# A change to a kernel

A Trainium2 kernel in raw Bass. Each change is traced through the code before it is run; then its result is given, and at the end why.

## The inputs

From the reference program:

~~~python
kernel_name = 'mk_gnn_ffn_d2_gnn_r8_4d6b20'
~~~

The reference program's inputs, by name, type and shape:

~~~text
x: float32 [1250, 512]
src: int32 [21250]
dst: int32 [21250]
L0_gnn_W: float32 [512, 512]
L0_gnn_b: float32 [512]
L0_gnn_gamma: float32 [512]
L0_gnn_beta: float32 [512]
L0_ffn_Wq: float32 [512, 1024]
L0_ffn_bq: float32 [1024]
L0_ffn_keys: float32 [8, 2, 256, 64]
L0_ffn_w_down: float32 [65536, 512]
L0_ffn_w_up: float32 [65536, 512]
L1_gnn_W: float32 [512, 512]
L1_gnn_b: float32 [512]
L1_ffn_W: float32 [8, 512, 512]
~~~

## The kernel

This version passes the check below. Parts that the changes do not touch are left out, as marked.

~~~python
from contextlib import ExitStack
import numpy as np
import concourse.bass as bass
from concourse import mybir
F32 = mybir.dt.float32
F16 = mybir.dt.float16
I32 = mybir.dt.int32
I16 = mybir.dt.int16
U32 = mybir.dt.uint32
ALU = mybir.AluOpType
ACT = mybir.ActivationFunctionType
AX = mybir.AxisListType
P = 128
N = 1250
D = 512
E = 21250
NT = -(-N // P)
NPAD = NT * P
LAST = N - (NT - 1) * P
FT = D // P
H = 8
NK = 256
HK = H * 8
EPS = 1e-5
SPAN = 2 * P
NS = -(-E // SPAN)
TAIL = E - (NS - 1) * SPAN
# ... lines 28 to 30 left out
EVEN = (NS - 1) // 16 * 16
LAST_EVEN = LAST // 16 * 16
WIN = 32
NW = NPAD // WIN
CODES = NT * WIN
FIXED = 2
KEYS = 2 * (NS + FIXED)
BLOCK = 44
TABLE = 4 * BLOCK
CHUNKS = [(0, 512), (512, 512), (1024, N - 1024)]
SPANS = [(0, 256), (256, 256), (512, 256), (768, 256), (1024, N - 1024)]
PARTS = [(c0, n, o) for c0, n in SPANS for o in range(FT)]
EARLY = (len(SPANS) - 1) * FT
# ... lines 44 to 50 stand in the diff
DEGREES = [(0, 512, 20), (512, 512, 36), (1024, NPAD - 1024, NW)]
FOUR_BANKS = 10
GS = 2
SHARES = 2
NG = HK // GS
RING = 10
SPARE = P - LAST
HELD = -(-LAST // SPARE)
WIDTH = -(-HK // (HELD + 1))
# ... lines 60 to 68 left out
MOST = (NPAD + BINS * (P - 1)) // P
# ... lines 70 to 75 left out
CLEARS = -(-PLACES * ROW // NPAD)
WIDE = [(0, 512), (512, 512), (1024, NPAD - 1024)]
NU = NT
class Places:
    def __init__(self, y_stats, y_inv, y_norm, y_copy, y_keep, queries, q_lag, scores, s_lag, m_lag, sums):
# ... lines 81 to 88 left out
        self.match, self.rows, self.index, self.exps, self.softmax = sums + 4, sums + 5, sums + 6, sums + 5, sums + 11
# ... lines 90 to 94 left out
FINAL.codes, FINAL.match, FINAL.rows, FINAL.index = 15, 16, 16, 17
# ... lines 96 to 102 left out
class AfterTile:
    def __init__(self, i):
        self.add, self.flip, self.stats, self.root, self.copy, self.inv = (9, 10, 10, 11, 12, 14) if i < NT - 1 else (8, 9, 9, 10, 11, 12)
# ... lines 106 to 126 left out
    at = q % 2 * 1024 + s * 512
# ... lines 128 to 132 left out
def lay_out(nc, ctx, k):
    def sb(name, cols, dt=F32, rows=P):
        return ctx.enter_context(nc.sbuf_tensor(name, [rows, cols], dt))
    k.AT = sb("AT", NT * NPAD)
    k.x = sb("x", NT * D)
    k.big = sb("big", 16 * 1024)
    k.outT = sb("outT", FT * NPAD)
# ... lines 140 to 155 left out
    k.w0 = k.big[:, 12800:14848]
    k.dinvB = k.big[:, 14848:16128]
    k.ones = k.big[:, 16128:16256]
    k.ei = k.big[0:NS, 0:2 * SPAN].bitcast(I32)
    k.ef = k.big[0:NS, 2 * SPAN:4 * SPAN]
    k.code = k.big[0:NS, 4 * SPAN:6 * SPAN]
    k.ov = k.big[0:NS, 3072:3072 + 4 * NW]
    k.em = k.outT[0:NS, 0:2 * SPAN].bitcast(I32)
    k.emf = k.outT[0:NS, 2 * SPAN:4 * SPAN]
# ... lines 165 to 168 left out
    def spare(at, n, rows=P):
        return k.big[0:rows, 11520 + at:11520 + at + n]
# ... lines 171 to 175 left out
    k.thr32 = spare(660, NW)
    k.thr32i = spare(700, NW).bitcast(I32)
    k.pairs = spare(740, NW, 1).bitcast(I32)
    k.hs = spare(780, NW)
    k.bnd = spare(820, NW // 2, 1).bitcast(I32)
    k.move = spare(860, 7 * WIN)
    k.mask = spare(1084, 4)
    k.table = k.front[:, :].bitcast(F16).rearrange("p (s c) -> p s c", c=TABLE)
    def kept_clear(j, n):
        return k.AT[:, j * NPAD + 2 * WIN:j * NPAD + 2 * WIN + n]
# ... lines 186 to 191 stand in the diff
    k.wq = k.qk[:, 0:4096]
    k.keys = k.qk[:, 4096:6144]
    k.takes = k.wq[:, 0:P]
    k.hosts = k.wq[:, P:(1 + HELD) * P].rearrange("p (h c) -> p h c", c=P)
    k.both = k.wq[:, (1 + HELD) * P:(1 + 2 * HELD) * P].rearrange("p (h c) -> p h c", c=P)
    k.routes = k.wq[:, (1 + 2 * HELD) * P:(1 + 3 * HELD) * P]
    k.g = [k.gt[:, :], k.h1bc[:, 0:D], k.h1bc[:, D:2 * D]]
    k.agg1 = k.outT
    k.w1_all = k.AT[:, 10496:10496 + FT * D]
    k.w1 = [k.w1_all[:, f * D:(f + 1) * D] for f in range(FT)]
    k.share = k.AT[:, 10496 + FT * D:10496 + FT * D + P]
    k.zx = [k.AT[:, t * ROW:(t + 1) * ROW] for t in range(NT)]
    k.zxv = k.AT[:, 0:NT * ROW].rearrange("p (t c) -> p t c", c=ROW)
    k.upper = k.y[:, 0:P]
    k.ones1 = k.y[:, P:2 * P]
    k.xb = [k.x[:, r * NPAD:r * NPAD + ROW] for r in range(XR)]
    k.zT = [k.yT, k.gt]
    k.zn = [k.h1bc[:, 0:D], k.h1bc[:, D:2 * D]]
    k.ident = sb("ident", P)
    k.eps = sb("eps", 1)
    k.thr = sb("thr", NT)
    k.thri = sb("thri", NT, I32)
    k.qcol = sb("qcol", 2, rows=NS)
    k.qcoli = sb("qcoli", 1, I32, rows=NS)
    k.iota8 = sb("iota8", 8)
    k.iota8h = sb("iota8h", 8, F16)
    k.iota8i = sb("iota8i", 8, I32)
    k.bins = sb("bins", BINS - 1)
    k.par = sb("par", 4 * FT + H)
    k.mm = sb("mm", 2, rows=NS)
# ... lines 222 to 227 stand in the diff
    k.deg = sb("deg", 3 * NT)
    k.dsq = sb("dsq", 3 * NT)
    k.dri = sb("dri", 3 * NT)
    k.comb = sb("comb", NT)
    k.bst = sb("bst", FT * len(SPANS) * 6)
    k.bmv = sb("bmv", 2 * FT)
    k.bsd = sb("bsd", FT)
    k.bsc = sb("bsc", 2 * FT)
# ... lines 236 to 287 left out
    k.at = piece(832, SLOTS)
# ... lines 289 to 293 left out
    k.banks = banks = [k.acc[s][:, b * 512:(b + 1) * 512] for s in range(2) for b in range(3)]
    k.TK = [k.tr[0][:, :], k.tr[1][:, :]]
    k.YT = banks[1]
    k.G = [banks[0], banks[2]]
    k.ZB = banks[0:2]
    k.RK = banks[4:6]
    k.Q = banks[1]
    k.S = k.acc[1][:, 0:1024].rearrange("p (c n) -> p c n", c=2)
    k.slot = [k.big[:, s * 1024:(s + 1) * 1024] for s in range(16)]
    k.slot += [k.AT[:, NT * NPAD // 2 + s * 1024:NT * NPAD // 2 + (s + 1) * 1024] for s in range(RING * GS - 16)]
    k.few = k.AT[:, 0:NT * NPAD // 2].bitcast(I16)
    k.few0 = k.wide[:, 0:NPAD // 2].bitcast(I16)
    k.Y = [banks[2], banks[5]]
    k.O = [k.tr[0][:, :], k.tr[1][:, :]]
    k.Yh = [banks[3], banks[4], banks[5], banks[1]]
    k.RT = banks[1]
    k.F = [k.tr[0][:, :], banks[2], banks[0], banks[3], banks[1], k.tr[1][:, :]]
    k.gather_psum = banks[1][:, 0:OWN]
    k.weight_psum = banks[1][:, 128:128 + OWN]
    k.early = [k.tr[0][:, :], k.tr[1][:, :], banks[2], banks[0]]
    k.S1 = [banks[0][:, 0:NK], banks[5][:, 0:NK]]
def program(nc, x_d, xt_d, src_d, dst_d, w0t_d, par_d, wq_d, keys_d, wdu_d, w1_d, b1_d, we_d, out_d):
    k = Net()
    with ExitStack() as ctx:
        k.nc = nc
        lay_out(nc, ctx, k)
        def sem(name):
            return ctx.enter_context(nc.semaphore(name))
# ... lines 322 to 329 left out
        k.x_in = sem("x_in")
        k.xt_in = [sem(f"xt_in{c}") for c in range(len(CHUNKS))]
        k.w_in = sem("w_in")
# ... lines 333 to 340 left out
        k.wsum_psum = sem("wsum_psum")
        k.wmean_ready = sem("wmean_ready")
        k.wc_dve = sem("wc_dve")
        k.hist_ready = sem("hist_ready")
        k.hist_psum = sem("hist_psum")
        k.hs_ready = sem("hs_ready")
        k.indeg_psum = sem("indeg_psum")
        k.table_ready = sem("table_ready")
        k.coef_ready = sem("coef_ready")
        k.xw_psum = sem("xw_psum")
        k.xw_kept = sem("xw_kept")
        k.xw_ready = sem("xw_ready")
# ... lines 353 to 358 stand in the diff
        k.lowT_ready = sem("lowT_ready")
        k.row_ready = sem("row_ready")
        k.bounds_ready = sem("bounds_ready")
        k.fixed_ready = sem("fixed_ready")
        k.looped_ready = sem("looped_ready")
        k.looped_used = sem("looped_used")
        k.acc_ready = sem("acc_ready")
        k.at_done = sem("at_done")
        k.degs_ready = sem("degs_ready")
# ... lines 368 to 469 left out
def sync_program(sp, k):
    sp.wait_ge(k.edges_pre, 1)
    full, even = (NS - 1) * SPAN, EVEN * SPAN
# ... lines 473 to 475 left out
    for c, d in enumerate((k.dst_d, k.src_d)):
        cols = slice(c * SPAN, (c + 1) * SPAN)
        sp.dma_start(k.ei[EVEN:NS - 1, cols], d[even:full].rearrange("(q n) -> q n", n=SPAN)).then_inc(k.edges_in, 16)
        sp.dma_start(k.ei[NS - 1:NS, c * SPAN:c * SPAN + TAIL],
                     d[full:E].rearrange("(q n) -> q n", q=1)).then_inc(k.edges_in, 16)
    sp.dma_start(k.w0.rearrange("p (f n) -> p f n", n=D),
                 k.w0t_d.rearrange("(f p) n -> p f n", p=P)).then_inc(k.w_in, 16)
    xT, xt_d = k.xT.rearrange("p (f n) -> p f n", n=NPAD), k.xt_d.rearrange("(f p) n -> p f n", p=P)
# ... lines 484 to 486 left out
    sp.dma_start(k.x[:, 0:(NT - 1) * D].rearrange("p (t d) -> p t d", d=D),
                 k.x_d[0:(NT - 1) * P, :].rearrange("(t p) d -> p t d", p=P)).then_inc(k.x_in, 16)
    sp.dma_start(k.x[0:LAST_EVEN, (NT - 1) * D:NT * D], k.x_d[(NT - 1) * P:(NT - 1) * P + LAST_EVEN, :]).then_inc(k.x_in, 16)
    sp.dma_start(k.x[LAST_EVEN:LAST, (NT - 1) * D:NT * D], k.x_d[(NT - 1) * P + LAST_EVEN:N, :]).then_inc(k.x_in, 16)
# ... lines 491 to 493 left out
    for c0 in range(0, PLACES * ROW, NPAD):
        n = min(NPAD, PLACES * ROW - c0)
        sp.dma_start(zeros[:, c0:c0 + n], k.stage[:, 0:n]).then_inc(k.cleared, 16)
    sp.wait_ge(k.acc_ready, NW)
# ... lines 498 to 515 left out
        at = place(r)
# ... lines 517 to 535 left out
def pool_program(pool, k):
    pool.memset(k.ei, NO_NODE).then_inc(k.edges_pre, 1)
    pool.iota(k.iotai, pattern=[[1, CODES]], base=0, channel_multiplier=0).then_inc(k.iota_made, 1)
    pool.iota(k.thr32i, pattern=[[WIN, NW]], base=0, channel_multiplier=0)
    pool.iota(k.qcoli[:, :], pattern=[[0, 1]], base=0, channel_multiplier=1)
    pool.memset(k.ident[:, :], 0.0)
    pool.memset(k.move, 1.0)
    pool.memset(k.ones, 1.0)
# ... lines 544 to 550 left out
    pool.affine_select(out=k.ident[:, :], in_=k.ident[:, :], compare_op=ALU.not_equal, fill=1.0, base=0,
# ... lines 552 to 562 left out
    pool.memset(k.key[:, 2 * NS:KEYS], NOWHERE)
    for codes in (k.hi16, k.lo16, k.src16):
        pool.memset(codes[:, 2 * NS:TABLE], float(P))
    pool.memset(k.xT.rearrange("p (f n) -> p f n", n=NPAD)[:, :, N:NPAD], 0.0)
    pool.tensor_scalar(k.bins[:, :], k.iota8[:, 0:BINS - 1], 0.5, -1.5, ALU.mult, ALU.add)
# ... lines 568 to 570 left out
    for t in range(NT):
        pool.tensor_scalar(k.dg[:, t * P:(t + 1) * P], k.ident[:, :], k.dri[:, t:t + 1], None, ALU.mult)
    pool.drain().then_inc(k.dg_ready, 1)
    def loops(t):
        return k.AT[:, t * NPAD + t * P:t * NPAD + (t + 1) * P]
    for t in range(NT):
        pool.wait_ge(k.at_done, (t + 1) * (P // WIN))
        pool.tensor_tensor(loops(t), loops(t), k.ident[:, :], ALU.add).then_inc(k.loops_done, 1)
    pool.wait_ge(k.sums_done, 1)
    for t in range(NT):
# ... lines 581 to 584 left out
        pool.tensor_tensor(loops(t), loops(t), k.ident[:, :], ALU.subtract)
        pool.drain()
        pool.tensor_copy(k.few[:, t * NPAD:(t + 1) * NPAD] if t else k.few0, k.AT[:, t * NPAD:(t + 1) * NPAD])
        pool.drain()
    pool.tensor_copy(k.few[:, 0:NPAD], k.few0)
# ... lines 590 to 637 left out
    pool.tensor_scalar(k.zxv[:, :, D + 2:ROW], k.ids.unsqueeze(2), -1.0, ID0, ALU.mult, ALU.add)
# ... lines 639 to 667 left out
def words_of(eng, k, w):
    _, words = k.nc.values_load_multi_w_load_instructions(k.bnd[0:1, w // 2:(w + BATCH) // 2], engines=[eng.engine],
                                                          min_val=0, max_val=(1 << 4 * BITS) - 1)
    return words
def rows_of(eng, words, w, first):
    word, at, most = words[w % BATCH // 2], w % 2 * 2 * BITS, (1 << BITS) - 1
    low = eng.snap((word >> at) & most)
    end = eng.snap(((word >> (at + BITS)) & most) + 1 + first)
    return low, eng.snap(low - first), end
def count_bank(k, w):
    return (k.banks[0], k.banks[1], k.tr[0], k.tr[1])[w % 4] if w >= FOUR_BANKS else k.banks[w % 2]
def column(eng, k, value, most):
    return k.nc.s_assert_within(eng.snap(value), 0, most,
                                skip_runtime_bounds_check_because="low <= row < NS, the looped row at most FIXED after it")
def XW_BANK(k, t):
    return k.banks[(3, 4, 5, 2)[t % 4]]
def act_program(act, k):
    copy = ACT.Copy
    act.wait_ge(k.iota_made, 1)
    act.activation(k.iota, k.iotai, copy)
    act.activation(k.iotaX, k.iotai[:, 0:P].unsqueeze(2).to_broadcast([P, P, BLOCK]), copy).then_inc(k.iota_ready, 1)
    def codes_of(table, bank):
        return act.activation(table[:, 0:2 * NS].rearrange("p (q b) -> p b q", b=2),
                              bank[:, 0:2 * NS].rearrange("p (b q) -> p b q", b=2), copy).then_inc(k.edgeT_done, 1)
    act.wait_ge(k.edgeT_ready, 1)
    codes_of(k.src16, k.banks[4])
# ... lines 694 to 696 left out
    codes_of(k.key, k.banks[5])
    act.wait_ge(k.wsum_psum, 1)
    act.activation(k.wmean, k.banks[2], copy, scale=1.0 / D).then_inc(k.wmean_ready, 1)
    def keep_counts(w):
        at = k.AT[:, :].rearrange("p (j c) -> p j c", c=NPAD)
        act.wait_ge(k.acc_ready, w + 1)
        act.activation(at[:, :, w * WIN:(w + 1) * WIN], count_bank(k, w)[:, 0:CODES].rearrange("p (j c) -> p j c", c=WIN),
                       copy).then_inc(k.at_done, 1)
    def xw(t):
        return k.xw[:, t * D:(t + 1) * D]
    def keep_xw(t):
        act.wait_ge(k.xw_psum, t + 1)
        if t < LATE:
            act.activation(xw(t), XW_BANK(k, t), copy).then_inc(k.xw_kept, 1)
        else:
            act.activation(xw(t), XW_BANK(k, t), copy, scale=k.comb[:, t:t + 1]).then_inc(k.xw_ready, 1)
    def scale_early():
        act.wait_ge(k.coef_ready, 1)
        act.drain()
        for t in range(LATE):
            act.activation(xw(t), xw(t), copy, scale=k.comb[:, t:t + 1]).then_inc(k.xw_ready, 1)
    def roots():
        act.wait_ge(k.degs_ready, 1)
        act.activation(k.dsq[:, 0:2 * NT], k.deg[:, 0:2 * NT], ACT.Sqrt).then_inc(k.degsq_ready, 1)
        act.wait_ge(k.stats0, 1)
        act.activation(k.rs[:, 0:NT], k.mv[:, NT:2 * NT], ACT.Sqrt, bias=k.eps[:, :]).then_inc(k.sd0_ready, 1)
    def spread(n):
        act.wait_ge(k.dinvB_psum, n)
        if n == 1:
            act.activation(k.dinvB[:, 0:512], k.tr[0][:, :], copy)
# ... lines 727 to 732 stand in the diff
        if name == "x8":
            scale_early()
        if name[0] == "x":
# ... lines 736 to 741 stand in the diff
            keep_counts(w)
        if w in (7, 8):
            spread(w - 6)
    def table_of(func, n):
        act.activation(k.warm[:, n:n + 1], k.eps[:, :], func)
    def row_roots(o):
        act.wait_ge(k.bnvar_ready, o + 2)
        act.activation(k.bsd[:, o:o + 2], k.bmv[:, FT + o:FT + o + 2], ACT.Sqrt, bias=k.eps[:, :]).then_inc(k.bnsd_ready, 1)
        table_of(ACT.Gelu, o + 1)
        act.wait_ge(k.bn_ready, o // 2 + 1)
    def gelu(o, i0, i1):
        piece = k.outT[:, o * NPAD + i0 * P:o * NPAD + i1 * P]
        act.activation(piece, piece, ACT.Gelu, bias=k.bsc[:, FT + o:FT + o + 1],
                       scale=k.bsc[:, o:o + 1]).then_inc(k.gelu_done, 1)
# ... lines 756 to 765 left out
    def y_root(i):
        act.wait_ge(k.yvar_ready, i + 1)
        act.activation(k.tsd[:, 0:1], k.tmv[:, 2:3], ACT.Sqrt, bias=k.eps[:, :]).then_inc(k.ysd_ready, 1)
    def x_root(i):
        act.wait_ge(k.xvar_ready, i + 1)
        act.activation(k.tsd[:, 1:2], k.tmv[:, 3:4], ACT.Sqrt, bias=k.eps[:, :]).then_inc(k.xsd_ready, 1)
    def copy_yT(i):
        act.wait_ge(k.yt_ready, i + 1)
        act.activation(k.yT[:, :], k.YT, copy).then_inc(k.yT_done, 1)
    def y_norm(i):
        act.wait_ge(k.yco_ready, i + 1)
        act.activation(k.y[:, :], k.x[:, i * D:(i + 1) * D], ACT.Identity, bias=k.yco[:, i % 2 * 2 + 1:i % 2 * 2 + 2],
                       scale=k.yco[:, i % 2 * 2:i % 2 * 2 + 1]).then_inc(k.y_ready, 1)
    def keep_y(i):
# ... lines 780 to 785 left out
        act.activation(k.Y[i % 2], k.x[:, i * D:(i + 1) * D], ACT.Identity, bias=k.yco[:, i % 2 * 2 + 1:i % 2 * 2 + 2],
                       scale=k.yco[:, i % 2 * 2:i % 2 * 2 + 1]).then_inc(k.y_kept, 1)
    def tables():
        own = k.ident[:, 0:LAST]
        guests = k.ident[:, 0:HELD * SPARE].rearrange("p (h c) -> p h c", c=SPARE)
        act.wait_ge(k.q_ready, 4 * NT)
        act.activation(k.takes[:, 0:LAST], own, copy)
        act.activation(k.takes[:, LAST:P], k.ident[:, LAST:P], copy, scale=0.0)
        act.activation(k.hosts[:, :, 0:LAST], own.unsqueeze(1).to_broadcast([P, HELD, LAST]), copy, scale=0.0)
        act.activation(k.hosts[:, :, LAST:P], guests, copy)
        act.activation(k.both[:, :, 0:LAST], own.unsqueeze(1).to_broadcast([P, HELD, LAST]), copy)
        act.activation(k.both[:, :, LAST:P], guests, copy).then_inc(k.tables_ready, 1)
    def keep_routes():
        act.wait_ge(k.routes_psum, 1)
        act.activation(k.routes, k.RT, copy).then_inc(k.routes_ready, 1)
    def copy_q(i, c):
# ... lines 802 to 804 left out
        for h in (2 * c, 2 * c + 1):
            act.activation(k.qT[:, (h % 4) * P:(h % 4 + 1) * P], k.Q[:, (h % 4) * P:(h % 4 + 1) * P], ACT.Identity,
                           bias=k.par[:, 4 * FT + h:4 * FT + h + 1]).then_inc(k.qT_done, 1)
    def copy_scores(i, h):
# ... lines 809 to 811 left out
        act.activation(k.sc[h % 2].rearrange("p (c n) -> p c n", c=2), k.S[:, :, 0:NK], copy).then_inc(k.sc_ready, 1)
    def widen(q):
# ... lines 814 to 818 left out
        for s, j in enumerate(UNIT_TILES[q // 3]):
            ins = act.activation(widened(k, q, s, n), k.few[:, j * NPAD + c0:j * NPAD + c0 + n], copy)
        ins.then_inc(k.wide_ready, 1)
    def scale_sums(t):
        act.wait_ge(k.g_used, (PAIRED - 1) * NU + t + 1)
        piece = k.agg1[:, t * D:(t + 1) * D]
        act.activation(piece, piece, copy, scale=k.dri[:, NT + t:NT + t + 1]).then_inc(k.sums_scaled, 1)
    def copy_xf(i):
# ... lines 827 to 829 left out
        act.activation(k.g[i % 3], k.TK[i % 2], copy).then_inc(k.xf_ready, 1)
    def keep_g(i):
        act.wait_ge(k.g_psum, i + 1)
        act.wait_ge(k.hco_ready, i + 1)
        act.activation(k.g[i % 3], k.TK[i % 2], copy, scale=k.hco[:, 0:1]).then_inc(k.g_kept, 1)
# ... lines 835 to 852 left out
    def tile(i):
        for g in range(groups_of(i)):
            if i and g == AfterTile(i).root:
                x_root(i - 1)
            if i and g == AfterTile(i).copy:
# ... lines 858 to 875 left out
            for s in range(GS):
                j = g * GS + s
                c = (n % DB) * GS + s
                to = k.ident[:, :] if i < NT - 1 else k.routes[:, j // WIDTH * P:(j // WIDTH + 1) * P]
                ins = act.activation(k.diag[:, c * P:(c + 1) * P], to, ACT.Relu,
                                     scale=k.inner[:, j:j + 1])
            ins.then_inc(k.diag_ready, 1)
    def first_scores(h):
# ... lines 884 to 886 left out
        act.activation(k.sc[h // 2 % 2].rearrange("p (c n) -> p c n", c=2), k.S[:, :, 0:NK], copy).then_inc(k.sc_ready, 1)
# ... lines 888 to 907 left out
    for a, b in BATCHES:
        act.wait_ge(k.var4_ready, b)
        act.activation(k.rs[:, a:b], k.mv[:, NT + a:NT + b], ACT.Sqrt, bias=k.eps[:, :]).then_inc(k.sd4_ready, 1)
    def norm_z(m, r, use):
        act.wait_ge(k.zn_ready, m)
        act.wait_ge(k.loaded[r], use * 16 + 16)
        act.activation(k.zn[r % 2], k.xb[r][:, 0:D], ACT.Identity, bias=k.xb[r][:, D + 1:D + 2],
                       scale=k.xb[r][:, D:D + 1]).then_inc(k.zn_ready, 1)
    def copy_zT(m, par):
        act.wait_ge(k.zt_ready, m + 1)
        act.activation(k.zT[par][:, :], k.ZB[par], copy).then_inc(k.zT_done, 1)
# ... lines 919 to 928 left out
def dve_program(dve, k):
    def stats(tile, t):
        dve.bn_stats(k.st[:, 6 * t:6 * t + 6], tile)
# ... lines 932 to 936 left out
    md, ms = k.emf[:, 0:SPAN], k.emf[:, SPAN:2 * SPAN]
    key, hi_ = k.code[:, 0:SPAN], k.code[:, SPAN:2 * SPAN]
    dve.tensor_copy(k.emf, k.em)
# ... lines 940 to 945 left out
    dve.tensor_tensor(ed, ed, md, ALU.subtract)
    dve.tensor_tensor(es, es, ms, ALU.subtract)
    dve.wait_ge(k.consts, 1)
    a, b = k.ov[:, 0:NW], k.ov[:, NW:2 * NW]
    low, high = k.ov[:, 2 * NW:3 * NW], k.ov[:, 3 * NW:4 * NW]
    dve.tensor_scalar(a, k.thr32[0:NS, :], k.mm[:, 1:2], None, ALU.is_le)
    dve.tensor_scalar(b, k.thr32[0:NS, :], float(WIN), k.mm[:, 0:1], ALU.add, ALU.is_gt)
    dve.drain()
    dve.tensor_tensor(a, a, b, ALU.mult)
    dve.tensor_scalar(hi_, ed, 1.0 / WIN, None, ALU.mult)
    dve.scalar_tensor_tensor(key, ed, float(NT), md, ALU.mult, ALU.add)
    dve.drain()
    dve.tensor_scalar(low, a, k.qcol[:, 0:1], FAR, ALU.mult, ALU.add)
    dve.tensor_scalar(high, a, k.qcol[:, 1:2], None, ALU.mult)
    dve.scalar_tensor_tensor(key, es, float(WIN) / P, key, ALU.mult, ALU.add)
    dve.drain().then_inc(k.codes_ready, 1)
    dve.tensor_reduce(k.mask, k.ident[:, :].rearrange("p (s c) -> p c s", c=4), AX.X, ALU.add)
    def one_hots(out, codes, n, block):
        cols = slice(block * BLOCK, (block + 1) * BLOCK)
        return dve.tensor_tensor(out[:, 0:n, cols], codes[:, cols].unsqueeze(1).to_broadcast([P, n, BLOCK]),
                                 k.iotaX[:, 0:n, :], ALU.is_equal)
    def histogram_hots():
        dve.wait_ge(k.edgeT_done, 4)
        for block in range(4):
            cols = slice(block * BLOCK, (block + 1) * BLOCK)
            dve.tensor_tensor(k.lo_hot[block].rearrange("p g s c -> p s g c"),
                              k.lo16[:, cols].rearrange("p (g c) -> p g c", c=4).unsqueeze(1).to_broadcast([P, WIN, BLOCK // 4, 4]),
                              k.iotaX[:, 0:WIN, :].rearrange("p s (g c) -> p s g c", c=4), ALU.is_equal)
            dve.tensor_tensor(k.hi_hot[block], k.hi16[:, cols].unsqueeze(1).to_broadcast([P, NW, BLOCK]),
                              k.iotaX[:, 0:NW, :], ALU.is_equal)
            dve.drain().then_inc(k.hist_ready, 1)
    def centered(f):
        dve.wait_ge(k.wmean_ready, 1)
        rows = k.w0[:, f * D:(f + 1) * D]
        dve.tensor_tensor(rows, rows, k.wmean, ALU.subtract).then_inc(k.wc_dve, 1)
    dve.wait_ge(k.lowT_ready, 1)
    lo, hi, ln, pos = (k.lh[:, c:c + 1] for c in range(4))
    dve.tensor_reduce(lo, k.acc[0][0:NW, 0:NS], AX.X, ALU.min)
    dve.tensor_reduce(hi, k.acc[0][0:NW, NS:2 * NS], AX.X, ALU.max)
    dve.drain()
    dve.tensor_scalar(pos, hi, 0.0, None, ALU.is_gt)
    dve.drain()
    dve.tensor_tensor(lo, lo, pos, ALU.mult)
    dve.drain()
    dve.tensor_tensor(ln, hi, lo, ALU.subtract)
    dve.drain()
    dve.tensor_scalar(ln, ln, -float(FIXED + 1), 0.0, ALU.add, ALU.max)
# ... lines 993 to 1019 stand in the diff
        if w >= 3:
            dve.wait_ge(k.acc_ready, w - 2)
        for row in range(FIXED):
            for c in range(2):
                ins = dve.tensor_scalar(k.fixed[w % 3][2 * row + c], k.iota,
                                        k.key[:, 2 * row + c:KEYS][:, bass.ds(base, 1)], -float(CODES * w),
                                        ALU.subtract, ALU.is_equal)
            ins.then_inc(k.fixed_ready, 1)
        if (w + 2) % BATCH == 0 and w + 2 < NW:
            later = words_of(dve, k, w + 2)
        with dve.Fori(first, end) as row:
            col = column(dve, k, (row + shift) * 2, 2 * (NS - 1))
            half = dve.snap((row & 1) * (2 * CODES))
            dve.wait_ge(k.looped_used, row + 1)
            for c in range(2):
                ins = dve.tensor_scalar(k.looped[:, c * CODES:][:, bass.ds(half, CODES)], k.iota,
                                        k.key[:, 2 * FIXED + c:KEYS][:, bass.ds(col, 1)],
                                        -float(CODES * w), ALU.subtract, ALU.is_equal)
            ins.then_inc(k.looped_ready, 1)
        return end, later if (w + 1) % BATCH == 0 else words, later
    def scaled_part(p):
# ... lines 1041 to 1044 left out
        dve.tensor_tensor(k.outT[:, o * NPAD + c0:o * NPAD + c0 + n], k.banks[2 + p % 4][:, 0:n], k.dinvB[:, c0:c0 + n],
                          ALU.mult).then_inc(k.scaled, 1)
    def part_stats(p):
# ... lines 1048 to 1050 left out
        dve.bn_stats(k.bst[:, (o * len(SPANS) + c) * 6:(o * len(SPANS) + c + 1) * 6], k.outT[:, o * NPAD + c0:o * NPAD + c0 + n])
    def residual(t):
        tile = k.x[:, t * D:(t + 1) * D]
        dve.tensor_scalar(tile, tile, k.pq[:, t:t + 1], k.pq[:, NT + t:NT + t + 1], ALU.mult, ALU.subtract)
    def out_degrees(n, t0, t1):
        c0, cols, _ = DEGREES[n]
        dve.tensor_reduce(k.degout[:, n * NT + t0:n * NT + t1],
                          k.AT[:, t0 * NPAD:t1 * NPAD].rearrange("p (j c) -> p j c", c=NPAD)[:, :, c0:c0 + cols], AX.X, ALU.add)
    at = marks(0, 0, words, None)
# ... lines 1060 to 1068 stand in the diff
                      k.mask.unsqueeze(1).to_broadcast([P, NW, 4]), ALU.mult)
# ... lines 1070 to 1085 stand in the diff
    dve.reciprocal(k.rs[:, NT:2 * NT], k.rs[:, 0:NT])
    dve.drain()
    dve.tensor_tensor(k.comb[:, :], k.rs[:, NT:2 * NT], k.dri[:, 0:NT], ALU.mult)
# ... lines 1089 to 1095 stand in the diff
            residual(w - 10)
        for n, (c0, cols, w0) in enumerate(DEGREES[:-1]):
            if w0 <= w < w0 + NT:
                if w == w0:
                    dve.wait_ge(k.loops_done, (c0 + cols) // P)
                out_degrees(n, w - w0, w - w0 + 1)
        if w - 2 in PART_AFTER:
            scaled_part(PART_AFTER[w - 2])
        if w - 5 in PART_AFTER:
            part_stats(PART_AFTER[w - 5])
    bmv = k.bmv[:, :].rearrange("p (c o) -> p o c", c=2)
    def row_stats(o):
        scaled_part(EARLY + o)
        part_stats(EARLY + o)
        dve.drain()
        dve.bn_aggr(bmv[:, o, :], k.bst[:, o * 6 * len(SPANS):(o + 1) * 6 * len(SPANS)]).then_inc(k.bnvar_ready, 1)
    def row_scales(o):
        rows, shifts = slice(o, o + 2), slice(FT + o, FT + o + 2)
        bias, gamma, beta = (k.par[:, c * FT + o:c * FT + o + 2] for c in range(3))
        dve.drain()
        dve.tensor_tensor(k.bnm[:, rows], k.bmv[:, rows], bias, ALU.add)
        dve.drain()
        dve.tensor_tensor(k.bnm[:, rows], bias, k.bnm[:, rows], ALU.subtract)
        dve.wait_ge(k.bnsd_ready, o // 2 + 1)
        dve.reciprocal(k.bsd[:, rows], k.bsd[:, rows])
        dve.drain()
        dve.tensor_tensor(k.bsc[:, rows], k.bsd[:, rows], gamma, ALU.mult)
        dve.drain()
        dve.tensor_tensor(k.bsc[:, shifts], k.bnm[:, rows], k.bsc[:, rows], ALU.mult)
# ... lines 1125 to 1127 left out
    dve.memset(k.outT[:, :].rearrange("p (o c) -> p o c", c=NPAD)[:, :, N:NPAD], 0.0)
# ... lines 1129 to 1149 left out
    def y_stats(i):
        dve.bn_stats(k.tst[:, 0:6], k.x[:, i * D:(i + 1) * D])
        dve.drain()
        dve.bn_aggr(k.tmv[:, 0:4:2], k.tst[:, 0:6]).then_inc(k.yvar_ready, 1)
    def y_inv(i):
# ... lines 1155 to 1158 left out
        dve.scalar_tensor_tensor(k.yco[:, i % 2 * 2 + 1:i % 2 * 2 + 2], k.tmv[:, 0:1], -1.0, inv, ALU.mult,
                                 ALU.mult).then_inc(k.yco_ready, 1)
# ... lines 1161 to 1164 left out
    def x_stats(i):
# ... lines 1166 to 1168 left out
        dve.bn_aggr(k.tmv[:, 1:4:2], k.tst[:, 6:12]).then_inc(k.xvar_ready, 1)
    def x_inv(i):
# ... lines 1171 to 1173 left out
        dve.tensor_tensor(k.hco[:, 0:1], k.tsd[:, 3:4], k.dri[:, i + 2 * NT:i + 2 * NT + 1], ALU.mult).then_inc(k.hco_ready, 1)
    def center_w1():
        dve.wait_ge(k.share_psum, 1)
        for f in range(FT):
            dve.tensor_tensor(k.w1[f], k.w1[f], k.G[0], ALU.subtract).then_inc(k.w1_centred, 1)
# ... lines 1179 to 1196 left out
    def sums():
        dve.drain()
        shape = [P, H, 8, 8]
        t1 = k.top[:, 0:HK].rearrange("p (h a) -> p h a", h=H).unsqueeze(3).to_broadcast(shape)
        t2 = k.top[:, HK:2 * HK].rearrange("p (h b) -> p h b", h=H).unsqueeze(2).to_broadcast(shape)
# ... lines 1202 to 1211 left out
    def codes():
        dve.drain()
        best = k.best[:, :].rearrange("p (h a) -> p h a", a=8)
        dve.tensor_tensor(k.sm[:, :].rearrange("p (h a) -> p h a", a=8), best,
                          best[:, :, 0:1].to_broadcast([P, H, 8]), ALU.subtract).then_inc(k.exp_in, 1)
# ... lines 1217 to 1220 left out
    def match():
        dve.drain()
        dve.tensor_tensor(k.pickh.rearrange("p (j a) -> p j a", a=8),
                          k.posf[:, :].unsqueeze(2).to_broadcast([P, 2 * HK, 8]),
                          k.iota8h[:, :].unsqueeze(1).to_broadcast([P, 2 * HK, 8]), ALU.is_equal)
    def rows():
        dve.drain()
        pick4 = k.pickh.rearrange("p (h j a) -> p h j a", h=2 * H, a=8)
        dve.tensor_tensor(pick4, pick4, k.topf[:, :].rearrange("p (h a) -> p h a", a=8).unsqueeze(2)
                          .to_broadcast([P, 2 * H, 8, 8]), ALU.mult)
    def index(i):
# ... lines 1232 to 1234 left out
        if i < NT - 1:
            dve.scalar_tensor_tensor(k.idx[i % 2][:, :], k.iab[:, 0:HK], float(NK), k.iab[:, HK:2 * HK],
                                     ALU.mult, ALU.add).then_inc(k.idx_ready, 1)
        else:
            dve.scalar_tensor_tensor(k.iab[:, 0:HK], k.iab[:, 0:HK], float(NK), k.iab[:, HK:2 * HK],
                                     ALU.mult, ALU.add).then_inc(k.rows_known, 1)
    def softmax(i):
# ... lines 1242 to 1247 left out
        dve.tensor_tensor(k.prob[:, (i % 2) * HK:(i % 2 + 1) * HK].rearrange("p (h a) -> p h a", a=8), ex,
                          k.ssum[:, H:2 * H].unsqueeze(2).to_broadcast([P, H, 8]), ALU.mult)
# ... lines 1250 to 1259 left out
    def search_step(i, at, g):
# ... lines 1261 to 1278 left out
        if g == at.rows:
            rows()
# ... lines 1281 to 1284 left out
    def tile(i):
        for g in range(groups_of(i)):
# ... lines 1287 to 1289 left out
            if i and g == AfterTile(i).stats:
# ... lines 1291 to 1312 left out
            for s in range(GS):
                j = g * GS + s
                row = k.slot[r * GS + s][:, 0:D]
                ins = dve.tensor_tensor_reduce(
                    out=row, in0=row, in1=k.Y[i % 2] if i < NT - 1 else k.Yh[j // WIDTH],
                    scale=k.prob[:, (i % 2) * HK + j:(i % 2) * HK + j + 1], scalar=0.0, op0=ALU.mult, op1=ALU.add,
                    accum_out=k.inner[:, j:j + 1])
# ... lines 1320 to 1339 left out
    def first_part(b):
        hh = H // SHARES
        at, n = b * hh * 8, hh * 8
# ... lines 1343 to 1346 left out
        t1 = k.top[:, at:at + n].rearrange("p (h a) -> p h a", h=hh).unsqueeze(3).to_broadcast(shape)
        t2 = k.top[:, HK + at:HK + at + n].rearrange("p (h b) -> p h b", h=hh).unsqueeze(2).to_broadcast(shape)
# ... lines 1349 to 1366 left out
        dve.tensor_tensor(marked.rearrange("p (j a) -> p j a", a=8),
                          k.posf[:, places].unsqueeze(2).to_broadcast([P, 2 * n, 8]),
                          k.iota8h[:, :].unsqueeze(1).to_broadcast([P, 2 * n, 8]), ALU.is_equal)
        dve.drain()
        marked4 = marked.rearrange("p (h j a) -> p h j a", h=2 * hh, a=8)
        dve.tensor_tensor(marked4, marked4, rows_of.rearrange("p (h a) -> p h a", a=8).unsqueeze(2)
                          .to_broadcast([P, 2 * hh, 8, 8]), ALU.mult)
# ... lines 1374 to 1376 left out
        dve.scalar_tensor_tensor(k.idx[0][:, heads], k.iab[:, 2 * at:2 * at + n], float(NK),
                                 k.iab[:, 2 * at + n:2 * (at + n)], ALU.mult, ALU.add).then_inc(k.idx_ready, 1)
# ... lines 1379 to 1387 left out
    dve.tensor_tensor(k.sm[:, :].rearrange("p (h a) -> p h a", a=8), sums_of,
                      sums_of[:, :, 0:1].to_broadcast([P, H, 8]), ALU.subtract).then_inc(k.exp_in, 1)
# ... lines 1390 to 1402 left out
    def row_scales(n):
# ... lines 1404 to 1406 left out
        mean = k.mv[:, a:b].unsqueeze(2)
        dve.reciprocal(inv, k.rs[:, a:b].unsqueeze(2))
        dve.tensor_tensor(k.z0[:, a:b].unsqueeze(2), k.zxv[:, a:b, 0:1], mean, ALU.subtract)
        dve.drain()
        dve.tensor_tensor(k.z0[:, a:b].unsqueeze(2), k.z0[:, a:b].unsqueeze(2), inv, ALU.mult)
        dve.scalar_tensor_tensor(k.zxv[:, a:b, D + 1:D + 2], mean, -1.0, inv, ALU.mult, ALU.mult)
        dve.drain()
    def binned(a, b, firsts):
        gtb = k.gtb.rearrange("p (t b) -> p t b", t=NT)[:, a:b, :]
        dve.tensor_tensor(gtb, k.bins[:, :].unsqueeze(1).to_broadcast([P, b - a, BINS - 1]),
                          firsts.to_broadcast([P, b - a, BINS - 1]), ALU.is_lt)
# ... lines 1418 to 1420 left out
        dve.tensor_tensor(k.sel.rearrange("p (t b) -> p t b", t=NT)[:, a:b, :],
                          k.iota8[:, :].unsqueeze(1).to_broadcast([P, b - a, BINS]),
                          k.mem[:, a:b].unsqueeze(2).to_broadcast([P, b - a, BINS]), ALU.is_equal).then_inc(k.sel_ready, 1)
# ... lines 1424 to 1430 left out
    def placed(n):
# ... lines 1432 to 1434 left out
        dve.tensor_tensor(rank, k.RK[0][:, a * BINS:b * BINS], k.sel[:, a * BINS:b * BINS], ALU.mult)
# ... lines 1436 to 1440 left out
        dve.scalar_tensor_tensor(k.posi[:, a:b], k.mem[:, a:b], float(NT * P), k.posn[:, a:b], ALU.mult, ALU.add)
        dve.drain().then_inc(k.pos_ready, 1)
    for t in range(NT):
# ... lines 1444 to 1449 left out
        dve.scalar_tensor_tensor(k.zx[t][:, 0:D], k.F[t % 6], k.dri[:, NT + t:NT + t + 1],
                                 k.x[:, t * D:(t + 1) * D], ALU.mult, ALU.add).then_inc(k.x3_done, 1)
        dve.drain()
        stats(k.zx[t][:, 0:D], t)
        if t == 0:
            dve.wait_ge(k.e_consts, 1)
            dve.tensor_tensor(k.lt8.rearrange("p (a b) -> p a b", a=BINS),
                              k.iota8[:, :].unsqueeze(1).to_broadcast([P, BINS, BINS]),
                              k.iota8[:, :].unsqueeze(2).to_broadcast([P, BINS, BINS]), ALU.is_lt)
        dve.drain()
        dve.bn_aggr(mv[:, t, :], k.st[:, 6 * t:6 * t + 6]).then_inc(k.var4_ready, 1)
        for n, (a, b) in enumerate(BATCHES[:-1]):
            if t == b:
                row_scales(n)
                binned(a, b, k.z0[:, a:b].unsqueeze(2))
# ... lines 1465 to 1467 left out
    binned(*BATCHES[-1], k.z0[:, BATCHES[-1][0]:NT].unsqueeze(2))
# ... lines 1469 to 1471 left out
    dve.tensor_tensor(cmp_, k.RK[1][:, 0:BINS].unsqueeze(2).to_broadcast([P, BINS, NT]),
                      k.thr[:, :].unsqueeze(1).to_broadcast([P, BINS, NT]), ALU.is_gt)
# ... lines 1474 to 1477 left out
    dve.tensor_tensor(lt8, lt8, k.tiles.unsqueeze(1).to_broadcast([P, BINS, BINS]), ALU.mult)
# ... lines 1479 to 1482 left out
    dve.tensor_tensor(cmps, k.base.unsqueeze(1).to_broadcast([P, SLOTS, BINS]),
                      k.iotas.unsqueeze(2).to_broadcast([P, SLOTS, BINS]), ALU.is_le)
# ... lines 1485 to 1487 left out
    dve.tensor_tensor(cmps, cmps, k.base.unsqueeze(1).to_broadcast([P, SLOTS, BINS]), ALU.mult)
    dve.tensor_scalar(k.bini, k.binf, -1.0, None, ALU.add)
    dve.scalar_tensor_tensor(k.at, k.binf, float(NT), k.iotas, ALU.mult, ALU.add)
# ... lines 1491 to 1493 left out
    dve.scalar_tensor_tensor(k.ati, k.at, -float(NT), k.begins, ALU.add, ALU.subtract)
# ... lines 1495 to 1499 left out
    dve.tensor_scalar(k.begun, k.iota8[:, 0:ROUNDS], float(XR), k.less, ALU.mult, ALU.is_lt)
# ... lines 1501 to 1507 left out
    def finish(m, r):
        dve.wait_ge(k.e_ready, m + 1)
        dve.tensor_scalar(k.oid[r], k.xb[r][:, D + 2:ROW], -1.0, ID0, ALU.mult, ALU.add)
# ... lines 1511 to 1513 left out
    for r in range(2):
        dve.wait_ge(k.loaded[r], 16)
        dve.tensor_scalar(k.zn[r], k.xb[r][:, 0:D], k.xb[r][:, D:D + 1], k.xb[r][:, D + 1:D + 2], ALU.mult,
# ... lines 1517 to 1524 left out
            finish(q * XR + r, r)
def pe_program(pe, k):
    ident = k.ident[:, :]
    pe.wait_ge(k.consts, 1)
    def flip_codes(bank, codes):
        for b in range(2):
            ins = pe.transpose(bank[:, b * NS:(b + 1) * NS], codes[:, b * P:(b + 1) * P],
                               k.ident[0:NS, 0:NS])
        return ins
# ... lines 1534 to 1539 stand in the diff
    for c in range(2):
# ... lines 1541 to 1553 stand in the diff
            pe.wait_ge(k.edgeT_done, 4)
        pe.wait_ge(k.xt_in[t // 4], 16)
        if t >= 4:
            pe.wait_ge(k.xw_kept, t - 3)
        for f in range(FT):
            if t == 0:
                pe.wait_ge(k.wc_dve, f + 1)
            ins = pe.matmul(XW_BANK(k, t), k.xT[:, f * NPAD + t * P:f * NPAD + (t + 1) * P], k.w0[:, f * D:(f + 1) * D],
                            start=(f == 0), stop=(f == FT - 1))
        ins.then_inc(k.xw_psum, 1)
    def histogram():
        for col in range(0, 2 * NS, 4):
# ... lines 1566 to 1568 left out
            ins = pe.matmul(k.tr[0][:, 0:4 * NW], k.lo_hot[block][:, at_ // 4].rearrange("p s c -> p (s c)"),
                            k.hi_hot[block][:, :, at_:at_ + 4],
                            start=(col == 0), stop=(col == 2 * NS - 4))
# ... lines 1572 to 1582 left out
    def window(w, first, words, later):
        low, shift, end = rows_of(pe, words, w, first)
        base = column(pe, k, low * 2, 2 * (NS - 1))
# ... lines 1586 to 1594 left out
        if (w + 2) % BATCH == 0 and w + 2 < NW:
            later = words_of(pe, k, w + 2)
        with pe.Fori(first, end) as row:
            col = column(pe, k, (row + shift) * 2, 2 * (NS - 1))
# ... lines 1599 to 1608 left out
    def spread_roots(tiles):
        for t in tiles:
            ins = pe.matmul(k.tr[t // 4 % 2][:, (t % 4) * P:(t % 4 + 1) * P], k.ones, k.dg[:, t * P:(t + 1) * P],
                            start=True, stop=True)
        ins.then_inc(k.dinvB_psum, 1)
    def part(p, tiles):
# ... lines 1615 to 1618 left out
            if p == 0:
                pe.wait_ge(k.xw_ready, NT)
            if p >= 4:
                pe.wait_ge(k.scaled, p - 3)
        for t in tiles:
            ins = pe.matmul(k.banks[2 + p % 4][:, 0:n], k.xw[:, t * D + o * P:t * D + (o + 1) * P],
                            k.AT[:, t * NPAD + c0:t * NPAD + c0 + n], start=(t == 0), stop=(t == NT - 1))
            if p == len(PARTS) - 1 and t < NT - 1:
                ins.then_inc(k.at_free, 1)
# ... lines 1628 to 1636 stand in the diff
            if name == "w0":
                pe.wait_ge(k.table_ready, 1)
            at = window(int(name[1:]), *at)
        elif name == "hist":
            histogram()
        else:
            in_degrees()
    for w in range(6, NW):
        at = window(w, *at)
# ... lines 1646 to 1654 left out
    for w in range(NW, 9 + 2 * EARLY):
        p, half = HALVES[w]
        part(p, range(half * NT // 2, (half + 1) * NT // 2))
    for p in range(EARLY, len(PARTS)):
        part(p, range(NT))
    def flip_gelu(i, bank, rows):
        for o in rows:
            ins = pe.transpose(bank[:, o * P:(o + 1) * P], k.outT[:, o * NPAD + i * P:o * NPAD + (i + 1) * P], ident)
        return ins
    def unread(bank, rows, times):
        for _ in range(times):
            pe.matmul(bank, ident, rows, start=True, stop=True)
# ... lines 1667 to 1676 left out
    def flip_y(i):
        pe.wait_ge(k.y_ready, i + 1)
        for f in range(FT):
            ins = pe.transpose(k.YT[:, f * P:(f + 1) * P], k.y[:, f * P:(f + 1) * P], ident)
# ... lines 1681 to 1700 left out
    def w1_means():
        pe.wait_ge(k.w1_in, 16)
        pe.wait_ge(k.few_done, 1)
        for f in range(FT):
            ins = pe.matmul(k.G[0], k.share, k.w1[f], start=(f == 0), stop=(f == FT - 1))
        ins.then_inc(k.share_psum, 1)
    def flip_x2(i):
        pe.wait_ge(k.x2_done, i + 1)
        for f in range(FT):
            ins = pe.transpose(k.TK[i % 2][:, f * P:(f + 1) * P], k.x[:, i * D + f * P:i * D + (f + 1) * P], ident)
        ins.then_inc(k.x2_flipped, 1)
    def times_w1(i, f):
# ... lines 1713 to 1716 left out
        ins = pe.matmul(k.TK[i % 2], k.g[i % 3][:, f * P:(f + 1) * P], k.w1[f], start=(f == 0), stop=(f == FT - 1))
# ... lines 1718 to 1741 left out
    def route():
        pe.wait_ge(k.tables_ready, 1)
        pe.wait_ge(k.qT_done, NT * H)
        for h in range(HELD):
            ins = pe.matmul(k.RT[:, h * P:(h + 1) * P], k.both[:, h, :], ident, start=True, stop=True)
# ... lines 1747 to 1753 left out
    def host_rows():
        rows = k.iab[:, 0:HK]
        pe.wait_ge(k.rows_known, 1)
        pe.wait_ge(k.routes_ready, 1)
        pe.matmul(k.gather_psum, k.takes, rows[:, 0:OWN], start=True, stop=False)
        for h in range(HELD):
            ins = pe.matmul(k.gather_psum[:, h * WIDTH:(h + 1) * WIDTH], k.hosts[:, h, :], rows[:, HK - WIDTH:HK],
# ... lines 1761 to 1862 left out
    def last_ranks():
        n = len(BATCHES) - 1
        a, b = BATCHES[n]
        before = k.cnt[:, a * BINS:(a + 1) * BINS]
# ... lines 1867 to 1869 left out
        for t in range(a, b - 1):
            pe.matmul(k.RK[0][:, (t + 1) * BINS:b * BINS].rearrange("p (t b) -> p t b", b=BINS), k.ones1,
                      k.sel[:, t * BINS:(t + 1) * BINS].unsqueeze(1).to_broadcast([P, b - 1 - t, BINS]), start=False, stop=False)
        pe.matmul(k.RK[0][:, a * BINS:b * BINS].rearrange("p (t b) -> p t b", b=BINS), k.ones1,
                  before.unsqueeze(1).to_broadcast([P, b - a, BINS]), start=False, stop=True).then_inc(k.rank_psum, 1)
# ... lines 1875 to 1892 left out
    def flip_z(m, r):
        pe.wait_ge(k.zn_ready, m + 1)
        for f in range(FT):
            ins = pe.transpose(k.ZB[r % 2][:, f * P:(f + 1) * P], k.zn[r % 2][:, f * P:(f + 1) * P], ident)
# ... lines 1897 to 1948 left out
~~~

## The check

Each version is built for the chip and then run in the instruction-level simulator with its race detector on. The run must end, and the outputs must be finite and agree with the reference within bounds. A version can fail by a data race, a semaphore race, a deadlock, NaN or inf, wrong values, a read of memory that it has not written, or a refusal by the build. The simulator fills memory that was never written with NaN and refuses most reads of bytes that still belong to an earlier tile.

## Change 1, to the kernel above

~~~diff
--- before.py
+++ after.py
@@ -44,7 +44,8 @@
 HALVES = {9 + i: (i // 2, i % 2) for i in range(2 * EARLY)}
 PART_AFTER = {w: p for w, (p, half) in HALVES.items() if half}
 TILES_OF = [2, 4, 6, 8, NT]
-ORDER = ["x0", "x1", "x2", "w0", "x3", "w1", "x4", "x5", "hist", "x6", "degs", "w2", "x7", "w3", "x8", "w4", "x9", "w5"]
+ORDER = ["x0", "x1", "x2", "x3", "x4", "w0", "x5", "w1", "x6", "hist", "w2", "degs", "x7", "w3", "x8", "w4", "x9", "w5"]
+SUMMED = {"x2": (0, 2), "x3": (2, 4), "w0": (4, 6), "w1": (6, 8), "x6": (8, NT)}
 LATE = 8
 BATCH = 8
 BITS = 7
@@ -186,6 +187,7 @@
     k.lo_hot = [kept_clear(b, WIN * BLOCK // 2).bitcast(F16).rearrange("p (g s c) -> p g s c", s=WIN, c=4) for b in range(4)]
     k.hi_hot = [kept_clear(4 + b, NW * BLOCK // 2).bitcast(F16).rearrange("p (s c) -> p s c", c=BLOCK) for b in range(4)]
     k.prod = kept_clear(8, 4 * NW)
+    k.unused = [k.AT[:, b * NPAD + 768:b * NPAD + 768 + D] for b in range(4)]
     hots = k.back[:, :].bitcast(F16)
     k.fixed = [[hots[:, (2 * FIXED * b + c) * CODES:(2 * FIXED * b + c + 1) * CODES] for c in range(2 * FIXED)] for b in range(3)]
     k.looped = hots[:, 6 * FIXED * CODES:(6 * FIXED + 4) * CODES]
@@ -222,6 +224,8 @@
     k.lh = sb("lh", 4, rows=NW)
     k.st = sb("st", 6 * NT)
     k.mv = sb("mv", 2 * NT)
+    k.rsum = sb("rsum", 2 * NT)
+    k.roff = sb("roff", 2 * NT)
     k.rs = sb("rs", 2 * NT)
     k.pq = sb("pq", 2 * NT)
     k.degout = sb("degout", 3 * NT)
@@ -353,6 +357,7 @@
         k.loops_done = sem("loops_done")
         k.sums_done = sem("sums_done")
         k.stats0 = sem("stats0")
+        k.summed = sem("summed")
         k.sd0_ready = sem("sd0_ready")
         k.edgeT_ready = sem("edgeT_ready")
         k.edgeT_done = sem("edgeT_done")
@@ -727,6 +732,15 @@
             act.activation(k.dinvB[:, 512:1024], k.tr[1][:, :], copy).then_inc(k.dinvB_ready, 1)
         else:
             act.activation(k.dinvB[:, 1024:NPAD], k.tr[0][:, 0:NPAD - 1024], copy).then_inc(k.dinvB_ready, 1)
+    def row_sums(t):
+        tile = k.x[:, t * D:(t + 1) * D]
+        if t == 0:
+            act.wait_ge(k.x_in, 48)
+        if t >= 2:
+            act.wait_ge(k.summed, 2 * t - 2)
+        act.activation(k.unused[t % 2 * 2], tile, copy, accum_out=k.rsum[:, t:t + 1]).then_inc(k.summed, 1)
+        act.activation(k.unused[t % 2 * 2 + 1], tile, ACT.Square, bias=tile[:, 0:1], scale=-1.0,
+                       accum_out=k.rsum[:, NT + t:NT + t + 1]).then_inc(k.summed, 1)
     for name in ORDER:
         if name == "x7":
             roots()
@@ -736,6 +750,9 @@
             keep_xw(int(name[1:]))
         if name[0] == "w":
             keep_counts(int(name[1:]))
+        if name in SUMMED:
+            for t in range(*SUMMED[name]):
+                row_sums(t)
     act.wait_ge(k.par_in, 16)
     for w in range(6, 9 + 2 * EARLY + 3):
         if w < NW:
@@ -993,27 +1010,38 @@
     dve.drain()
     dve.scalar_tensor_tensor(lo, ln, float(1 << BITS), lo, ALU.mult, ALU.add)
     dve.drain().then_inc(k.bounds_ready, 1)
+    dve.wait_ge(k.row_ready, 1)
+    dve.tensor_copy(k.pairs, k.banks[1][0:1, 0:NW])
+    dve.drain()
+    odd = k.pairs[:, 1:NW:2]
+    dve.tensor_scalar(odd, odd, 2 * BITS, None, ALU.logical_shift_left)
+    dve.drain()
+    dve.tensor_tensor(k.bnd, k.pairs[:, 0:NW:2], odd, ALU.bitwise_or)
+    dve.drain().then_inc(k.bounds_ready, 1)
+    for f in range(FT):
+        centered(f)
     dve.wait_ge(k.iota_ready, 1)
     dve.wait_ge(k.pads_made, 1)
     dve.wait_ge(k.edgeT_done, 1)
     one_hots(k.table, k.src16, P, 0)
-    dve.wait_ge(k.row_ready, 1)
-    dve.tensor_copy(k.pairs, k.banks[1][0:1, 0:NW])
-    dve.drain()
-    odd = k.pairs[:, 1:NW:2]
-    dve.tensor_scalar(odd, odd, 2 * BITS, None, ALU.logical_shift_left)
-    dve.drain()
-    dve.tensor_tensor(k.bnd, k.pairs[:, 0:NW:2], odd, ALU.bitwise_or)
-    dve.drain().then_inc(k.bounds_ready, 1)
     one_hots(k.table, k.src16, P, 1)
-    for f in range(FT):
-        centered(f)
     one_hots(k.table, k.src16, P, 2)
     words = words_of(dve, k, 0)
     one_hots(k.table, k.src16, P, 3)
     dve.drain().then_inc(k.table_ready, 1)
     dve.wait_ge(k.edgeT_done, 4)
     mv = k.mv[:, :].rearrange("p (c t) -> p t c", c=2)
+    def row_moments():
+        dve.wait_ge(k.summed, 2 * NT)
+        firsts = k.x[:, :].rearrange("p (t d) -> p t d", d=D)[:, :, 0:1]
+        dve.tensor_scalar(k.mv[:, 0:NT], k.rsum[:, 0:NT], 1.0 / D, None, ALU.mult)
+        dve.drain()
+        dve.tensor_tensor(k.roff[:, 0:NT].unsqueeze(2), k.mv[:, 0:NT].unsqueeze(2), firsts, ALU.subtract)
+        dve.drain()
+        dve.tensor_tensor(k.roff[:, NT:2 * NT], k.roff[:, 0:NT], k.roff[:, 0:NT], ALU.mult)
+        dve.drain()
+        dve.scalar_tensor_tensor(k.mv[:, NT:2 * NT], k.rsum[:, NT:2 * NT], 1.0 / D, k.roff[:, NT:2 * NT], ALU.mult, ALU.subtract)
+        dve.drain().then_inc(k.stats0, 1)
     def marks(w, first, words, later):
         low, shift, end = rows_of(dve, words, w, first)
         base = column(dve, k, low * 2, 2 * (NS - 1))
@@ -1060,9 +1088,6 @@
     at = marks(1, *at)
     histogram_hots()
     at = marks(2, *at)
-    dve.wait_ge(k.x_in, 48)
-    for t in range(NT // 2):
-        stats(k.x[:, t * D:(t + 1) * D], t)
     dve.wait_ge(k.hist_psum, 1)
     prod = k.prod.rearrange("p (h c) -> p h c", c=4)
     dve.tensor_tensor(prod, k.tr[0][:, 0:4 * NW].rearrange("p (h c) -> p h c", c=4),
@@ -1070,16 +1095,13 @@
     dve.drain()
     dve.tensor_reduce(k.hs, prod, AX.X, ALU.add)
     dve.drain().then_inc(k.hs_ready, 1)
-    for t in range(NT // 2, NT):
-        stats(k.x[:, t * D:(t + 1) * D], t)
+    at = marks(3, *at)
     dve.wait_ge(k.indeg_psum, 1)
     dve.tensor_scalar(k.deg[:, 0:NT], k.tr[1][:, 0:NT], 1.0, None, ALU.add)
     dve.tensor_scalar(k.deg[:, NT:2 * NT], k.tr[1][:, 0:NT], 1.0, None, ALU.max)
     dve.drain().then_inc(k.degs_ready, 1)
-    for t in range(NT):
-        dve.bn_aggr(mv[:, t, :], k.st[:, 6 * t:6 * t + 6])
-    dve.drain().then_inc(k.stats0, 1)
-    at = marks(3, *at)
+    row_moments()
+    at = marks(4, *at)
     dve.wait_ge(k.degsq_ready, 1)
     dve.reciprocal(k.dri[:, 0:2 * NT], k.dsq[:, 0:2 * NT])
     dve.wait_ge(k.sd0_ready, 1)
@@ -1089,7 +1111,7 @@
     dve.drain().then_inc(k.coef_ready, 1)
     dve.tensor_scalar(k.pq[:, 0:NT], k.rs[:, NT:2 * NT], 1.0, None, ALU.add)
     dve.tensor_tensor(k.pq[:, NT:2 * NT], k.rs[:, NT:2 * NT], k.mv[:, 0:NT], ALU.mult)
-    for w in range(4, 9 + 2 * EARLY + 5):
+    for w in range(5, 9 + 2 * EARLY + 5):
         if w < NW:
             at = marks(w, *at)
         if w >= 10 and w < 10 + NT:
@@ -1534,6 +1556,13 @@
     pe.wait_ge(k.codes_ready, 1)
     flip_codes(k.banks[4], k.emf[:, SPAN:2 * SPAN])
     flip_codes(k.tr[1], k.emf[:, 0:SPAN]).then_inc(k.edgeT_ready, 1)
+    pe.matmul(k.banks[3], k.ident[0:NS, :], k.emf[:, 0:D], start=True, stop=True)
+    def weight_sums(rows):
+        for f in rows:
+            ins = pe.matmul(k.banks[2], k.ones, k.w0[:, f * D:(f + 1) * D], start=(f == 0), stop=(f == FT - 1))
+        return ins
+    pe.wait_ge(k.w_in, 16)
+    weight_sums(range(2))
     pe.wait_ge(k.codes_ready, 2)
     flip_codes(k.tr[0], k.code[:, SPAN:2 * SPAN])
     flip_codes(k.banks[5], k.code[:, 0:SPAN]).then_inc(k.edgeT_ready, 1)
@@ -1541,13 +1570,9 @@
         ins = pe.transpose(k.acc[0][0:NW, c * NS:(c + 1) * NS], k.ov[:, (2 + c) * NW:(3 + c) * NW],
                            k.ident[0:NS, 0:NS])
     ins.then_inc(k.lowT_ready, 1)
-    pe.wait_ge(k.w_in, 16)
-    for f in range(FT):
-        ins = pe.matmul(k.banks[2], k.ones, k.w0[:, f * D:(f + 1) * D], start=(f == 0), stop=(f == FT - 1))
-        if f == 1:
-            pe.wait_ge(k.bounds_ready, 1)
-            pe.matmul(k.banks[1][0:1, 0:NW], k.lh[:, 0:1], k.ident[0:NW, 0:NW], start=True, stop=True).then_inc(k.row_ready, 1)
-    ins.then_inc(k.wsum_psum, 1)
+    weight_sums(range(2, FT)).then_inc(k.wsum_psum, 1)
+    pe.wait_ge(k.bounds_ready, 1)
+    pe.matmul(k.banks[1][0:1, 0:NW], k.lh[:, 0:1], k.ident[0:NW, 0:NW], start=True, stop=True).then_inc(k.row_ready, 1)
     def weighted(t):
         if t == 0:
             pe.wait_ge(k.pads_made, 1)
@@ -1628,9 +1653,10 @@
         if tiles[-1] == NT - 1:
             ins.then_inc(k.agg_ready, 1)
     pe.sem_inc(k.looped_used, 2)
-    pe.wait_ge(k.bounds_ready, 2)
-    at = 0, words_of(pe, k, 0), None
     for name in ORDER:
+        if name == "x1":
+            pe.wait_ge(k.bounds_ready, 2)
+            at = 0, words_of(pe, k, 0), None
         if name[0] == "x":
             weighted(int(name[1:]))
         elif name[0] == "w":
~~~

### Trace

1. Hunks, in order.
   - `ORDER` is reshuffled (`w0` after `x4`, `w2` before `degs`) and `SUMMED` is new.
   - `k.unused`: four 512-column scratch areas in `AT`.
   - `rsum`, `roff`: [128, 20] fp32 each. New semaphore `summed`.
   - ACT `row_sums`, run after the names in `SUMMED`.
   - DVE: the `row_ready` block and `centered` move ahead of `one_hots`; `row_moments` replaces `bn_stats`/`bn_aggr` on `x`.
   - DVE: the stats loops go, `marks(3)` moves up, `marks(4)` leaves the loop, which starts at 5.
   - PE: an unread matmul into `banks[3]`; the weight sums are split around the code transposes; the row matmul moves after `wsum_psum`.
   - PE: the wait for `bounds_ready` 2 moves to `x1`.

2. Constants. N=1250 gives NT=10, NPAD=1280, LAST=98, NW=40. E=21250 gives NS=84, so 2*NS=168. CODES=320, FT=4.

3. Does `k.unused` overlap the one-hots? `k.unused[b]` is columns 768 to 1280 of block b, b=0..3. `lo_hot[b]` is `kept_clear(b, 32*44//2)`: columns 64 to 64+704=768 of block b. They touch and do not overlap. `hi_hot` is in blocks 4 to 7 and `prod` in block 8. `keep_counts(w)` writes columns 32w to 32w+32 of every block, so it reaches column 768 only at w=24. By then ACT has passed `act.wait_ge(k.stats0, 1)`, which DVE raises after `dve.wait_ge(k.summed, 2 * NT)`. Closed.

4. `row_sums` reuse. t=0 and t=1 use pairs (0,1) and (2,3). At t=2 the wait is `summed` 2, both writes of t=0; at t=9 it is 16, both writes of t=7. Only ACT increments, and its queue is strict FIFO. `SUMMED` covers 0-2, 2-4, 4-6, 6-8, 8-10: all ten tiles, 20 increments, matching `2 * NT`. `x_in` 48 is the three printed loads. Whether rows 98 to 127 of tile 9 are filled is in lines left out; the removed `bn_stats` read the same rows.

5. Are the moments right? The second accumulator sums (x0 - x)^2 through `scale=-1.0` and `bias=tile[:, 0:1]`. Divided by D, less (mean - x0)^2, this is the variance. `mv[:, 0:NT]` holds means and `mv[:, NT:2*NT]` variances, the layout that `roots` reads. Each dependent pair has a drain between. Values hold.

6. The unread matmul: `k.ident[0:NS, :]` and `k.emf[:, 0:D]` are [84,128] and [84,512], output one bank. `emf` was already read by the two `flip_codes` calls above it. `banks[3]` is next written by `x0`, with `start=True`, on the same engine. `edgeT_ready` 1 fires before this read of `emf`. Does a release of `emf` hang on it? ACT then writes `src16`, whose address is left out; DVE's next printed step waits for `lowT_ready`, later on PE. No printed writer strikes `emf` between `edgeT_ready` 1 and `lowT_ready`.

7. Split weight sums: f=0 starts the group in `banks[2]`, and the transposes between go to `tr[0]`, `banks[5]` and `banks[0]`. The bits of bank 2 survive, since the Trainium skill's PSUM page confines a clear to the bank written. f=3 ends it and signals `wsum_psum`. Intact.

8. Cycle check at the start. PE: `lowT_ready`, `wsum_psum`, wait `bounds_ready` 1, row matmul, `row_ready`. DVE: `lowT_ready`, `bounds_ready` 1, wait `row_ready`, `bounds_ready` 2, then `centered` on `wmean_ready`. PE `x0` needs `wc_dve` f+1, which DVE gives after `bounds_ready` 2. PE meets `bounds_ready` 2 at `x1`, before the first window. No cycle.

9. Cycle check around `marks(3)` and `marks(4)`. `marks(3)` waits for `acc_ready` 1, and its loop waits for `looped_used`, which PE starts at 2; only from a third loop row on does that need a count raised by PE in `w3`, past `degs` and `x7`. `degs` follows `hs_ready`, given before `marks(3)`; `x7` asks `xw_kept` 4, done by ACT at `x3`. `marks(4)` would need PE `w4` only from a third loop row on; `x8` asks `xw_kept` 5, done at `x4`. ACT's `roots` waits for `degs_ready` after `marks(3)`, and `scale_early` for `coef_ready` after `marks(4)`; neither blocks the printed needs of `w3` or `w4`. No cycle in the printed lines.

10. Now the reorder of `hist`, `w2`, `degs` against the `AT` scratch. `k.prod = kept_clear(8, 4 * NW)` is columns 64 to 224 of block 8. `keep_counts(2)` writes `at[:, :, 64:96]`, all ten blocks, hence AT columns 8*1280+64 to 8*1280+96: the first 32 columns of `prod`. Question: what holds that write until `prod` has been read?

11. Old order: `hist`, `x6`, `degs`, `w2`. The in-degree product takes `hs`, which DVE makes from `prod`, so PE could finish window 2 only after `hs_ready`. New PE order: `x6`, `hist`, `w2`, `degs`. Window 2 needs the marks of `marks(2)`, which DVE issues before it waits for `hist_psum`. So after `hist` PE can go straight through window 2 and raise `acc_ready` to 3.

12. ACT then: after `x6` and `row_sums(8)`, `row_sums(9)`, `hist` does nothing in its loop and `w2` calls `keep_counts(2)`. Its only wait is `act.wait_ge(k.acc_ready, w + 1)`, that is 3. Meanwhile DVE does `dve.wait_ge(k.hist_psum, 1)`, the multiply into `prod`, a drain, and `tensor_reduce(k.hs, prod, ...)`. No printed edge runs from that reduce to ACT: `hs_ready` goes to the in-degree product, now behind `w2`. Lines 1586 to 1594 of `window` are left out, but are unchanged and had no such need in the old order.

13. The one-hots themselves: `lo_hot` and `hi_hot` also cover columns 64 to 96, but their reader is `hist` on PE, which completes in order before `w2`'s matmuls raise `acc_ready` 3. Those two are covered; `prod` alone is exposed.

14. Weighing. The operands are legal, the values right and no cycle appears. The ACT write of window 2's counts and DVE's write and read of `prod` share block 8, columns 64 to 96, with nothing ordering them. If the orders fall badly, `hs` or the counts of window 2 are also damaged, but the race detector should report the unordered pair first. The forecast is a data race on `prod` in `AT`.

Verdict before the run: it fails with a data race (chance of passing: 8 in 100).

### Result

The version failed with a data race.

~~~text
RaceCondition: Single-core race (core 0)
WRITE(AT) without proper synchronization with prior op READ(AT) which is DVE instruction #63, but this WRITE is only synchronized with DVE instructions through #61.
Prior Instruction I-5451 : DVE TensorReduce out=[dt.float32@big_set+12300:[[16384, 128], [1, 40]]] in=[dt.float32@AT_set+10304:[[12800, 128], [4, 40], [1, 4]]] op=AluOpType.add axis=AxisListType.X 
Current Instruction I-2961 : ACT Activation wait:S[acc_ready]>=3 out=[dt.float32@AT_set+64:[[12800, 128], [1280, 10], [1, 32]]] in=[dt.float32@acc0_set:[[1536, 128], [1, 320]], 0, 1, 0] func=ActivationFunctionType.Copy  update:S[at_done]++1
~~~

## Trying a fix

Step 12 found it: `keep_counts(2)` is the write to `AT` at 64, held only by `acc_ready` 3; DVE instruction #63 reduces `prod` at 10304. ACT must wait for `hs_ready` 1. Waiting there keeps the new `ORDER`, whereas moving `degs` back would undo part of it.

~~~diff
--- before.py
+++ after.py
@@ -705,4 +705,6 @@
     def keep_counts(w):
         at = k.AT[:, :].rearrange("p (j c) -> p j c", c=NPAD)
+        if w == 2:
+            act.wait_ge(k.hs_ready, 1)
         act.wait_ge(k.acc_ready, w + 1)
         act.activation(at[:, :, w * WIN:(w + 1) * WIN], count_bank(k, w)[:, 0:CODES].rearrange("p (j c) -> p j c", c=WIN),
~~~

`hs_ready` rises on a DVE drain behind both the multiply and the reduce, so the whole life of `prod` precedes the ACT write, and later windows follow in ACT order. DVE needs only `hist_psum` and earlier marks for it, none of which needs `at_done` 3, so no cycle appears. PE `w4` is the first to need that count. A second race hidden behind this one, perhaps in left-out lines, is the main risk. Chance of passing: 84 in 100.

The patched version passed the check.

The run confirms that waiting for `hs_ready` 1 before `keep_counts(2)` removes the race and brings no deadlock in the simulator; the patched version was not run on a chip. It cures the fault and keeps the change whole. It gives up the overlap of the copy in all ten blocks with the reduce, though only block 8 is shared. That PE `w4` first needs the count is a guess at left-out window lines. That nothing DVE needs before `hs_ready` waits for `at_done` 3 also rests in part on left-out lines of `histogram` and `window`; the run shows only that no deadlock came of it.

## Why change 1 failed

A write must be ordered after another engine's earlier read of the same bytes; the message and the code decide this. The Trainium skill's architecture page calls unsynced concurrent access a real hazard. Before the change `w2` came after `degs`, whose product likely waited for `hs_ready`; those PE lines are left out. A chip could sum overwritten products or lose window 2's counts in block 8; not run.

The trace in hindsight. The forecast was right, and by the real cause: steps 10 to 12 decided it. Step 6 is false where it says "DVE's next printed step waits for `lowT_ready`": after the printed `codes_ready` increment DVE first issues `dve.tensor_reduce(k.mask, ...)`, which writes `big`, not `emf`, so its close stands. Step 11 rests on left-out lines for "The in-degree product takes `hs`"; so do step 9, for "`degs` follows `hs_ready`" and for `looped_used` "raised by PE in `w3`", and step 12, for the claim that lines 1586 to 1594 "had no such need in the old order". The patched version keeps the new order, the split weight sums, the unread matmul and `row_sums`, which settles the doubts of steps 3 to 9 for the check. No second fault was named.

To carry over. When a stage order is changed, list the scratch buffers laid inside a result buffer and check that each write of results into those columns is still ordered, directly or through other waits, after the scratch's last use. An order once given by a stage in between can go away with the move.
